# A change to a kernel

A Trainium2 kernel in Tile. Each change is traced through the code before it is run; then its result is given, and at the end why.

## The inputs

The reference program's inputs, by name, type and shape:

~~~text
x: float32 [8, 48, 48, 192]
L0_conv_in_proj_w: float32 [768, 192]
L0_conv_conv_w: float32 [384, 1, 3, 3]
L0_conv_conv_b: float32 [384]
L0_conv_x_proj_w: float32 [4, 44, 384]
L0_conv_dt_w: float32 [4, 384, 12]
L0_conv_dt_bias: float32 [4, 384]
L0_conv_A_logs: float32 [1536, 16]
L0_conv_Ds: float32 [1536]
L0_conv_ln_w: float32 [384]
L0_conv_ln_b: float32 [384]
L0_conv_out_proj_w: float32 [192, 384]
L1_conv_in_proj_w: float32 [4, 768, 192]
L1_conv_conv_w: float32 [4, 384, 1, 3]
L1_conv_conv_b: float32 [4, 384]
L1_conv_x_proj_w: float32 [4, 44, 384]
L1_conv_dt_proj_w: float32 [4, 384, 12]
L1_conv_dt_proj_b: float32 [4, 384]
L1_conv_A_log: float32 [4, 384, 16]
L1_conv_D_skip: float32 [4, 384]
L1_conv_out_proj_w: float32 [4, 192, 384]
~~~

## The kernel

This version passes the check below.

~~~python
from contextlib import ExitStack
import numpy as np
import concourse.bass as bass
import concourse.tile as tile
from concourse import mybir
from concourse.masks import make_identity
from concourse._compat import with_exitstack
F32 = mybir.dt.float32
AF = mybir.ActivationFunctionType
ALU = mybir.AluOpType
PSUM = bass.MemoryType.PSUM
DRAM = bass.MemoryType.DRAM
NIMG = 8
S = 48
L = S * S
C = 192
CP = 96
NM = 2
DI = 384
P = 128
NJ = 3
N = 16
R = 12
E = R + 2 * N
RT = 8
T = RT * S
NC = L // T
TB = T // P
NS = 2
NSEG = N * NJ
MID = (10, 26)
GROUP = 6
DIRECT = ((5, 11), (5, 11))
EVERY = (99, 6)
def mirrored(ap):
    (pstep, pnum), (step, num) = ap.ap
    return bass.AP(ap.tensor, ap.offset + (num - 1) * step, [(pstep, pnum), (-step, num)])
def rows(ap):
    return ap.rearrange("p (a b) -> p a b", b=S)
class Common:
    def __init__(self, ctx, tc):
        self.tc, self.nc = tc, tc.nc
        nc = self.nc
        self.const = ctx.enter_context(tc.tile_pool(name="const", bufs=1))
        self.ps_y = ctx.enter_context(tc.tile_pool(name="ps_y", bufs=1, space=PSUM))
        self.ps_b = ctx.enter_context(tc.tile_pool(name="ps_b", bufs=3, space=PSUM))
        self.ps_w = ctx.enter_context(tc.tile_pool(name="ps_w", bufs=1, space=PSUM))
        self.dram = ctx.enter_context(tc.tile_pool(name="dram", bufs=1, space=DRAM))
        self.bcd = ctx.enter_context(tc.tile_pool(name="bcd", bufs=3, space=DRAM))
        self.later = []
        self.free = [0, 1]
        self.ident = self.const.tile([P, P], F32, name="ident")
        make_identity(nc, self.ident)
        self.gmat = self.const.tile([CP, CP], F32, name="gmat")
        nc.gpsimd.memset(self.gmat, 1.0 / GROUP)
        g3 = self.gmat.rearrange("p (g c) -> p g c", c=GROUP)
        ng = CP // GROUP
        nc.gpsimd.affine_select(
            out=g3, in_=g3, compare_op=ALU.is_ge, fill=0.0,
            base=0, pattern=[[-GROUP, ng], [0, GROUP]], channel_multiplier=1,
        )
        nc.gpsimd.affine_select(
            out=g3, in_=g3, compare_op=ALU.is_ge, fill=0.0,
            base=GROUP - 1, pattern=[[GROUP, ng], [0, GROUP]], channel_multiplier=-1,
        )
    def tables(self):
        self.nc.scalar.preload_act_table_set("natural_log_exp_and_others")
    def bank(self, name):
        while not self.free:
            yield None
        k = self.free.pop(0)
        return self.ps_w.tile([P, 512], F32, tag=f"wk{k}", name=name), k
    def give(self, k):
        self.free.append(k)
    def negative_exp(self, a):
        self.nc.scalar.activation(a, a, AF.Exp)
        self.nc.vector.tensor_scalar(a, a, -1.0, None, ALU.mult)
    def diagonals(self, out, w):
        for i in range(w.shape[1]):
            self.nc.vector.tensor_scalar(out[:, i, :], self.ident, w[:, i : i + 1], None, ALU.mult)
    def group_norm(self, pool, st, scale, shift, eps):
        nc = self.nc
        mv = pool.tile([CP, NM, 2], F32, tag="gn_mv", name="gn_mv", bufs=2)
        for m in range(NM):
            nc.vector.bn_aggr(mv[:, m, :], st[:, m].rearrange("p c s -> p (c s)"))
        mean = pool.tile([CP, NM], F32, tag="gn_mean", name="gn_mean", bufs=2)
        ps, k = yield from self.bank("gn_ps")
        nc.tensor.matmul(ps[:CP, :NM], self.gmat, mv[:, :, 0], start=True, stop=True)
        yield 1, 2
        nc.vector.tensor_copy(mean, ps[:CP, :NM])
        d = pool.tile([CP, NM], F32, tag="gn_d", name="gn_d", bufs=2)
        nc.vector.tensor_tensor(d, mv[:, :, 0], mean, ALU.subtract)
        nc.vector.tensor_tensor(d, d, d, ALU.mult)
        nc.vector.tensor_tensor(d, d, mv[:, :, 1], ALU.add)
        yield 0, 2
        nc.tensor.matmul(ps[:CP, 2 * NM : 3 * NM], self.gmat, d, start=True, stop=True)
        yield 1, 2
        nc.vector.tensor_scalar(scale, ps[:CP, 2 * NM : 3 * NM], eps, None, ALU.add)
        self.give(k)
        nc.scalar.activation(scale, scale, AF.Sqrt)
        self.tables()
        yield 0, 2
        nc.vector.reciprocal(scale, scale)
        nc.vector.scalar_tensor_tensor(shift, mean, -1.0, scale, ALU.mult, ALU.mult)
        yield 0, 1
    def project(self, pool, pair):
        nc = self.nc
        dts = []
        bc = self.bcd.tile([2, N, T], F32, tag="bc", name="bc")
        bt = pool.tile([P, 2, TB, E], F32, tag="bt", name="bt", bufs=2)
        for i, item in enumerate(pair):
            wts = item["wts"]
            ps, k = yield from self.bank("xd_ps")
            psv = rows(ps[:E, :T])
            for j in range(NJ):
                nc.tensor.matmul(
                    psv, wts["xp"][:, j, :], item["u"](j), start=(j == 0), stop=(j == NJ - 1)
                )
                yield 1, j // (NJ - 1)
            xd = pool.tile([E, T], F32, tag="xd", name="xd", bufs=1)
            nc.scalar.copy(xd, ps[:E, :T])
            self.give(k)
            nc.sync.dma_start(bc[i], xd[R + N : E, :])
            yield 0, 2
            ps, k = yield from self.bank("bt_ps")
            for b in range(TB):
                nc.tensor.transpose(
                    ps[:, b * E : (b + 1) * E], xd[:, b * P : (b + 1) * P], self.ident[:E, :E]
                )
            yield 0.5, 1
            nc.scalar.copy(bt[:, i].rearrange("p b e -> p (b e)"), ps[:, : TB * E])
            self.give(k)
            while item["before"] and not item["before"].get("decayed"):
                yield None
            dt = pool.tile([P, NJ, T], F32, tag="dt", name="dt", bufs=3)
            dts.append(dt)
            for j in range(NJ):
                ps, k = yield from self.bank("dt_ps")
                nc.tensor.matmul(
                    ps[:, :T], wts["dtw"][:, j * P : (j + 1) * P], xd[:R, :], start=True, stop=True
                )
                yield 0.7, 1
                nc.vector.tensor_scalar(
                    dt[:, j, :], ps[:, :T], wts["dtb"][:, j : j + 1], None, ALU.add
                )
                self.give(k)
            item.update(bt=bt[:, i], bc=bc[i])
        yield 0, 1
        for item, dt in zip(pair, dts):
            nc.scalar.activation(dt, dt, AF.Softplus)
            item["dt"] = dt
        self.tables()
    def product(self, pool, item, j):
        if j == 0:
            item["du"] = pool.tile([P, NJ, T], F32, tag="du", name="du", bufs=2)
        self.nc.gpsimd.tensor_tensor(
            rows(item["du"][:, j, :]), rows(item["dt"][:, j, :]), item["u"](j), ALU.mult
        )
        item["multiplied"] = j == NJ - 1
    def turned(self, pool, item):
        nc, du = self.nc, item["du"]
        dtu = pool.tile([P, TB, DI], F32, tag="dtu", name="dtu", bufs=2)
        for b in range(TB):
            ps, k = yield from self.bank("du_ps")
            for j in range(NJ):
                nc.tensor.transpose(
                    ps[:, j * P : (j + 1) * P], du[:, j, b * P : (b + 1) * P], self.ident
                )
            yield 0.5, 1
            nc.scalar.copy(dtu[:, b, :], ps[:, :DI])
            self.give(k)
        item["dtu"] = dtu
    def spread(self, pool, bc, n):
        t = pool.tile([P, 2, T], F32, tag="cc", name="cc", bufs=3)
        row = bc[n : n + 2, :]
        src = bass.AP(row.tensor, row.offset, [(0, P), (1, 2 * T)])
        self.nc.sync.dma_start(t.rearrange("p n t -> p (n t)"), src)
        return t
    def stream(self, pool, items, direct, every, begin, decay, scan, finish, rate, held):
        nc = self.nc
        total = len(items) * NSEG
        das, bts, ccs, bps, hs = {}, {}, {}, {}, {}
        work = self.later
        state = dict(credit=0.0)
        def advance(s, until=None):
            state["credit"] = min(state["credit"] + rate, 2 * rate)
            tried = set()
            while "dt" not in until if until else state["credit"] > 0:
                able = [w for w in work if (until or w[1] <= s) and id(w) not in tried]
                if not able:
                    return
                w = min(able, key=lambda w: w[0])
                try:
                    did = next(w[2])
                except StopIteration:
                    work.remove(w)
                    continue
                if did is None:
                    tried.add(id(w))
                    continue
                tried.clear()
                state["credit"] -= did[0]
                w[1] = s + did[1]
        def decays(s):
            i, r = divmod(s, NSEG)
            n, j = divmod(r, NJ)
            item = items[i]
            if s % NS == 0:
                das[s // NS] = decay()
            a, views = das[s // NS]
            dst, src = views(a[:, s % NS, :], item["dt"][:, j, :])
            nc.scalar.activation(dst, src, AF.Exp, scale=item["A"][:, j, n : n + 1])
            item["decayed"] = r == NSEG - 1
        def fetch(s):
            i, r = divmod(s, NSEG)
            if r % (2 * NJ) == 0:
                ccs[i, r // (2 * NJ)] = self.spread(pool, items[i]["bc"], r // NJ)
        tiles = [(n, b) for n in range(N) if n not in direct for b in range(TB)]
        def weigh(s):
            i, r = divmod(s, NSEG)
            item = items[i]
            p, r = divmod(r, 2 * NJ)
            todo = [(n, b) for n in (2 * p, 2 * p + 1) if n not in direct for b in range(TB)]
            if r >= len(todo):
                return
            n, b = todo[r]
            if b == 0:
                bts[i, n] = pool.tile([P, TB, DI], F32, tag="bT", name="bT", bufs=3)
            to, of, by = bts[i, n][:, b, :], item["dtu"][:, b, :], item["bt"][:, b, R + n : R + n + 1]
            if tiles.index((n, b)) % every == every - 1:
                nc.gpsimd.tensor_tensor(to, of, by.to_broadcast((P, DI)), ALU.mult)
            else:
                nc.scalar.activation(to, of, AF.Copy, scale=by)
        def place(s):
            i, r = divmod(s, NSEG)
            n, j = divmod(r, NJ)
            item = items[i]
            bps[s] = ps = self.ps_b.tile([P, 512], F32, tag="b", name="b")
            for b in range(TB):
                if n in direct:
                    of = item["bt"][:, b, R + n : R + n + 1].to_broadcast((P, P))
                else:
                    of = bts[i, n][:, b, j * P : (j + 1) * P]
                nc.tensor.transpose(ps[:, b * P : (b + 1) * P], of, self.ident)
        def multiply(s):
            i, r = divmod(s, NSEG)
            n, j = divmod(r, NJ)
            if n in direct:
                b = bps[s][:, :T]
                nc.vector.tensor_tensor(b, b, items[i]["du"][:, j, :], ALU.mult)
        def gather(f):
            i, r = divmod(f * NS, NSEG)
            p, r = divmod(r // NS, NJ)
            cc, h = ccs[i, p], hs[f]
            c = cc if r == 1 else cc[:, r // 2, :].unsqueeze(1).to_broadcast((P, NS, T))
            nc.gpsimd.tensor_tensor(h, h, c, ALU.mult)
        def add(s):
            i, r = divmod(s, NSEG)
            n, j = divmod(r, NJ)
            item = items[i]
            if r == 0:
                item["sum"] = [
                    self.ps_y.tile([P, 512], F32, tag=f"y{b}", name="y") for b in range(TB)
                ]
            h = hs[s // NS]
            for b in range(TB):
                nc.tensor.matmul(
                    item["sum"][b][:, j * P : (j + 1) * P], h[:, s % NS, b * P : (b + 1) * P],
                    self.ident, is_transpose=True, skip_group_check=True,
                    start=(n == 0 and j == 0), stop=(n == N - 1 and j == NJ - 1),
                )
            if s % NS == NS - 1:
                del hs[s // NS]
        def leave(item):
            yt = pool.tile([P, TB, DI], F32, tag="yt", name="yt", bufs=1)
            for b in range(TB):
                nc.scalar.copy(yt[:, b, :], item["sum"][b][:, :DI])
            def y(j):
                ps, k = yield from self.bank("yb_ps")
                for b in range(TB):
                    nc.tensor.transpose(
                        ps[:, b * P : (b + 1) * P], yt[:, b, j * P : (j + 1) * P], self.ident
                    )
                yield 0.5, 1
                return ps[:, :T], k
            item["y"] = y
            return finish(item)
        def prepare(p):
            yield from begin(p)
            yield from self.project(pool, items[2 * p : 2 * p + 2])
        for i, item in enumerate(items):
            item["before"] = items[i - 3] if i >= 3 else None
        DECAY, WEIGH, FETCH, PLACE, ADD = 5, 8, 10, 2, 5
        for _ in prepare(0):
            pass
        for j in range(NJ):
            self.product(pool, items[0], j)
        for _ in self.turned(pool, items[0]):
            pass
        adds = []
        for s in range(-FETCH, total + ADD + 2):
            i, r = divmod(s, NSEG)
            if 0 <= s < total and i + 1 < len(items):
                if r == ADD + 2 and i % 2 == 0 and i + 2 < len(items):
                    work.append([s + NSEG + MID[1] - ADD - 6, s, prepare(i // 2 + 1)])
                at, odd = divmod(r - MID[i % 2], 2)
                if 0 <= at < NJ and not odd:
                    advance(s, items[i + 1])
                    self.product(pool, items[i + 1], at)
                elif at == NJ and not odd:
                    work.append([(i + 1) * NSEG - WEIGH - 1, s, self.turned(pool, items[i + 1])])
            if 0 <= s + FETCH < total:
                fetch(s + FETCH)
            if 0 <= s + WEIGH < total:
                weigh(s + WEIGH)
            if 0 <= s + DECAY < total:
                decays(s + DECAY)
            if 0 <= s + PLACE < total:
                place(s + PLACE)
            if 0 <= s < total:
                if r % NS == 0:
                    hs[s // NS] = pool.tile([P, NS, T], F32, tag="h", name="h", bufs=held)
                multiply(s)
                scan(items[i], r, hs[s // NS], das[s // NS][0], bps.pop(s))
                if r % NS == NS - 1:
                    das.pop(s // NS)
            if s > 0 and s % NS == 0 and s <= total:
                gather(s // NS - 1)
            if s >= 0:
                advance(s)
            if 0 <= s - ADD < total:
                adds.append(s - ADD)
            if i == 0 or not ADD <= r < ADD + 2:
                for at in adds[:2]:
                    add(at)
                del adds[:2]
            if r == ADD - 1 and i > 0:
                work.append([s + NSEG // 2, s + 3, leave(items[i - 1])])
        while work:
            s += 1
            advance(s)
@with_exitstack
def layer0(ctx, cm, x, x2, w, norm):
    tc, nc = cm.tc, cm.nc
    wp = ctx.enter_context(tc.tile_pool(name="l0_w", bufs=1))
    pool = ctx.enter_context(tc.tile_pool(name="l0_p", bufs=2))
    def load(name):
        t = wp.tile(list(w[name].shape), F32, name=f"l0_{name}")
        nc.scalar.dma_start(t, w[name])
        return t
    cw, cb, xp, dtw, dtb = [load(n) for n in ("conv_w", "conv_b", "xp", "dtw", "dtb")]
    A, D, lnw, lnb, wout = [load(n) for n in ("A", "D", "ln_w", "ln_b", "out")]
    cm.negative_exp(A)
    diag = wp.tile([P, NJ * 9, P], F32, name="l0_diag")
    cm.diagonals(diag, cw.rearrange("p j k -> p (j k)"))
    dsum = wp.tile([P, NJ], F32, name="l0_dsum")
    nc.vector.tensor_tensor(dsum, D[:, 0, :], D[:, 1, :], ALU.add)
    nc.vector.tensor_tensor(dsum, dsum, D[:, 2, :], ALU.add)
    nc.vector.tensor_tensor(dsum, dsum, D[:, 3, :], ALU.add)
    ones = wp.tile([P, P], F32, name="l0_ones")
    nc.gpsimd.memset(ones, 1.0 / DI)
    eps = wp.tile([P, 1], F32, name="l0_eps")
    nc.gpsimd.memset(eps, 1e-6)
    pad = wp.tile([P, S + 2, S + 2], F32, name="pad")
    nc.gpsimd.memset(pad, 0.0)
    u = wp.tile([P, NJ, L], F32, name="u")
    acc = wp.tile([P, NJ, L], F32, name="acc")
    carry = wp.tile([P, N * NJ], F32, name="carry")
    win = wp.tile(list(w["in"].shape), F32, name="l0_in")
    zs = [cm.dram.tile([P, NJ, L], F32, name=f"z{b}") for b in range(NIMG)]
    vs = [cm.dram.tile([P, NJ, L], F32, name=f"v{b}") for b in range(NIMG)]
    def piece(b, c):
        xc = pool.tile([CP, NM, T], F32, tag="xc", name="xc", bufs=4)
        nc.sync.dma_start(xc, x[b][:, :, c * T : (c + 1) * T])
        return xc
    stats, done = {}, set()
    def prologue(b):
        gn = pool.tile([CP, 2, NM], F32, tag="gn", name="gn", bufs=2)
        nc.sync.dma_start(win, w["in"])
        st = pool.tile([CP, NM, NC, 6], F32, tag="gn_st", name="gn_st", bufs=1)
        nxt = piece(b, 0)
        for c in range(NC):
            xc, nxt = nxt, piece(b, c + 1) if c + 1 < NC else None
            yield 0, 4
            for m in range(NM):
                nc.vector.bn_stats(st[:, m, c, :], xc[:, m, :])
        yield from cm.group_norm(pool, st, gn[:, 0], gn[:, 1], 1e-5)
        wb = pool.tile([P, 2 * NJ], F32, tag="wb", name="wb", bufs=1)
        ps, k = yield from cm.bank("wb_ps")
        for j in range(2 * NJ):
            for m in range(NM):
                nc.tensor.matmul(
                    ps[:, j : j + 1], win[:, m, j * P : (j + 1) * P], gn[:, 1, m : m + 1],
                    start=(m == 0), stop=(m == NM - 1),
                )
            yield 0.5, j // (2 * NJ - 1)
        nc.vector.tensor_copy(wb, ps[:, : 2 * NJ])
        cm.give(k)
        for m in range(NM):
            nc.scalar.activation(win[:, m, :], win[:, m, :], AF.Copy, scale=gn[:, 0, m : m + 1])
        for j in range(NJ):
            nxt = piece(b, 0)
            yield 0, 8
            for c in range(NC):
                xc, nxt = nxt, piece(b, c + 1) if c + 1 < NC else None
                for i in (j, NJ + j):
                    ps, k = yield from cm.bank("xi_ps")
                    for m in range(NM):
                        nc.tensor.matmul(
                            ps[:, :T], win[:, m, i * P : (i + 1) * P], xc[:, m, :],
                            start=(m == 0), stop=(m == NM - 1),
                        )
                        yield 1, m
                    if i < NJ:
                        nc.vector.tensor_scalar(
                            pad[:, 1 + c * RT : 1 + (c + 1) * RT, 1 : S + 1], rows(ps[:, :T]),
                            wb[:, i : i + 1], None, ALU.add,
                        )
                    else:
                        z = pool.tile([P, T], F32, tag="v", name="zv", bufs=2)
                        nc.scalar.activation(z, ps[:, :T], AF.Identity, bias=wb[:, i : i + 1])
                        nc.sync.dma_start(zs[b][:, j, c * T : (c + 1) * T], z)
                    cm.give(k)
            yield 0, 2
            for c in range(NC):
                ps, k = yield from cm.bank("cv_ps")
                for t in range(9):
                    ky, kx = divmod(t, 3)
                    nc.tensor.matmul(
                        rows(ps[:, :T]), diag[:, j * 9 + t, :],
                        pad[:, c * RT + ky : (c + 1) * RT + ky, kx : kx + S],
                        start=(t == 0), stop=(t == 8),
                    )
                    yield 1, t // 8
                v = pool.tile([P, T], F32, tag="v", name="v", bufs=2)
                nc.scalar.activation(v, ps[:, :T], AF.Identity, bias=cb[:, j : j + 1])
                cm.give(k)
                nc.sync.dma_start(vs[b][:, j, c * T : (c + 1) * T], v)
        done.add(b)
    def enter(b, part):
        q = slice(part * L // 3, (part + 1) * L // 3)
        if part == 0:
            assert b in done
            for i in range(3):
                qi = slice(i * L // 3, (i + 1) * L // 3)
                nc.sync.dma_start(u[:, :, qi], vs[b][:, :, qi])
            yield 0, 8
        nc.scalar.activation(u[:, :, q], u[:, :, q], AF.Silu)
        cm.tables()
        yield 0, 4
    def tail(b, c):
        cs = slice(c * T, (c + 1) * T)
        a = acc[:, :, cs]
        xr = piece(b, c)
        yield 0, 1
        ps, k = yield from cm.bank("mu_ps")
        for j in range(NJ):
            nc.tensor.matmul(ps[:, :T], ones, a[:, j, :], start=(j == 0), stop=(j == NJ - 1))
            yield 1, j // (NJ - 1)
        nc.vector.tensor_tensor(
            a, a, ps[:, :T].unsqueeze(1).to_broadcast((P, NJ, T)), ALU.subtract
        )
        cm.give(k)
        yield 0, 1
        sq = pool.tile([P, NJ, T], F32, tag="z", name="sq", bufs=1)
        nc.scalar.activation(sq, a, AF.Square)
        yield 0, 2
        ps, k = yield from cm.bank("var_ps")
        for j in range(NJ):
            nc.tensor.matmul(ps[:, :T], ones, sq[:, j, :], start=(j == 0), stop=(j == NJ - 1))
            yield 1, j // (NJ - 1)
        rs = sq[:, 0, :]
        nc.scalar.activation(rs, ps[:, :T], AF.Ln, bias=eps)
        cm.give(k)
        nc.scalar.activation(rs, rs, AF.Exp, scale=-0.5)
        yield 0, 2
        nc.vector.tensor_tensor(a, a, rs.unsqueeze(1).to_broadcast((P, NJ, T)), ALU.mult)
        yield 0, 1
        z = pool.tile([P, NJ, T], F32, tag="z", name="z", bufs=1)
        nc.sync.dma_start(z, zs[b][:, :, cs])
        for j in range(NJ):
            nc.scalar.activation(
                a[:, j, :], a[:, j, :], AF.Identity,
                bias=lnb[:, j : j + 1], scale=lnw[:, j : j + 1],
            )
        yield 0, 8
        yield 0, 1
        nc.scalar.activation(z, z, AF.Silu)
        cm.tables()
        yield 0, 2
        for j in range(NJ):
            nc.gpsimd.tensor_tensor(a[:, j, :], a[:, j, :], z[:, j, :], ALU.mult)
            yield 0, 2
        if c == 0:
            stats[b] = pool.tile([CP, NM, NC, 6], F32, tag="x2_st", name="x2_st", bufs=1)
        st = stats[b]
        for m in range(NM):
            ps, k = yield from cm.bank("o_ps")
            for j in range(NJ):
                nc.tensor.matmul(
                    ps[:CP, :T], wout[:, j, m * CP : (m + 1) * CP], a[:, j, :],
                    start=(j == 0), stop=(j == NJ - 1),
                )
                yield 1, j // (NJ - 1)
            nc.vector.tensor_tensor(xr[:, m, :], xr[:, m, :], ps[:CP, :T], ALU.add)
            cm.give(k)
            nc.vector.bn_stats(st[:, m, c, :], xr[:, m, :])
        nc.sync.dma_start(x2[b][:, :, cs], xr)
        if c == NC - 1:
            yield from cm.group_norm(pool, st, norm[:, b, 0], norm[:, b, 1], 1e-5)
        done.add((b, c))
    def seen(t, j, k, c):
        order = "p (h w) -> p h w" if k % 2 == 0 else "p (h w) -> p w h"
        return t[:, j, :].rearrange(order, w=S)[:, c * RT : (c + 1) * RT, :]
    items = []
    for b in range(NIMG):
        for k in range(4):
            rev = k >= 2
            order = range(NC - 1, -1, -1) if rev else range(NC)
            for n, c in enumerate(order):
                items.append(dict(
                    b=b, k=k, c=c, reverse=rev, start=(n == 0), last=(n == NC - 1), A=A[:, k],
                    wts=dict(xp=xp[:, k], dtw=dtw[:, k, :], dtb=dtb[:, k, :]),
                    u=lambda j, k=k, c=c: seen(u, j, k, c),
                ))
    per = 4 * NC
    def begin(p):
        b, i = divmod(2 * p, per)
        if i < NC:
            while p > 0 and not items[2 * p - 1].get("multiplied"):
                yield None
            yield from enter(b, i // 2)
    def decay():
        return pool.tile([P, NS, T], F32, tag="a", name="a", bufs=4), lambda a, dt: (a, dt)
    def scan(item, at, h, a, b):
        order = mirrored if item["reverse"] else (lambda v: v)
        if item["start"] and at == 0:
            nc.gpsimd.memset(carry, 0.0)
        s = at % NS
        nc.vector.tensor_tensor_scan(
            order(h[:, s, :]), order(a[:, s, :]), order(b[:, :T]),
            carry[:, at : at + 1], ALU.mult, ALU.add,
        )
        if s == NS - 1 and not item["last"]:
            nc.gpsimd.tensor_copy(
                carry[:, at + 1 - NS : at + 1], h[:, :, 0 if item["reverse"] else T - 1]
            )
    def finish(item):
        b, k, c, y = item["b"], item["k"], item["c"], item["y"]
        for j in range(NJ):
            yj, bank = yield from y(j)
            yj = rows(yj)
            a = seen(acc, j, k, c)
            if k == 0:
                nc.vector.scalar_tensor_tensor(
                    a, seen(u, j, k, c), dsum[:, j : j + 1], yj, ALU.mult, ALU.add
                )
            else:
                nc.vector.tensor_tensor(a, a, yj, ALU.add)
            cm.give(bank)
    tails = {}
    def closing(item):
        b, k, c = item["b"], item["k"], item["c"]
        if k == 0 and b > 0:
            while (b - 1, c) not in done:
                yield next(tails[b - 1], (0, 0))
        yield from finish(item)
        if k == 3 and item["last"]:
            tails[b] = meanwhile(b)
            cm.later.append([1e9, 0, tails[b]])
    def meanwhile(b):
        for c in range(NC):
            yield from tail(b, c)
        if b + 2 < NIMG:
            yield from prologue(b + 2)
    for _ in prologue(0):
        pass
    if NIMG > 1:
        cm.later.append([1e9, 0, prologue(1)])
    cm.stream(pool, items, DIRECT[0], EVERY[0], begin, decay, scan, closing, 0.55, 5)
@with_exitstack
def layer1_stage(ctx, cm, stage, src, x2, dst, w, norm):
    tc, nc = cm.tc, cm.nc
    wp = ctx.enter_context(tc.tile_pool(name=f"s{stage}_w", bufs=1))
    pool = ctx.enter_context(tc.tile_pool(name=f"s{stage}_p", bufs=2))
    def load(name):
        v = w[name]
        v = v[:, 2 * stage : 2 * stage + 2]
        t = wp.tile(list(v.shape), F32, name=f"s{stage}_{name}")
        nc.scalar.dma_start(t, v)
        return t
    win, cw, cb, xp, dtw, dtb = [load(n) for n in ("in", "conv_w", "conv_b", "xp", "dtw", "dtb")]
    A, D, wout = [load(n) for n in ("A", "D", "out")]
    cm.negative_exp(A)
    K = 3
    das = [wp.tile([P, NS, T], F32, name=f"s{stage}_da{i}") for i in range(6)]
    for da in das:
        nc.gpsimd.memset(da.rearrange("p n (s t) -> p (n s) t", t=S)[:, :, 0], 0.0)
    def lines(xn, m, d):
        r = rows(xn[:, m, :])
        if d == 0:
            return r
        part, seqs, (step, num) = r.ap
        return bass.AP(r.tensor, r.offset + (num - 1) * step, [part, seqs, (-step, num)])
    raws, xns = {}, {}
    def fetch(b):
        raws[b] = wp.tile([CP, NM, L], F32, tag="raw", name="raw")
        nc.sync.dma_start(raws[b], src[b])
    made, gated, finished = set(), set(), set()
    def inputs(p):
        b, c = divmod(p, NC)
        xn = xns[p % 2] = pool.tile([CP, NM, T], F32, tag="xn", name="xn", bufs=2)
        for m in range(NM):
            to = rows(xn[:, m, :])
            of = raws[b][:, m, :].rearrange("p (b a) -> p a b", a=S)[:, c * RT : (c + 1) * RT, :]
            if stage == 0:
                nc.scalar.activation(
                    to, of, AF.Identity,
                    scale=norm[:, b, 0, m : m + 1], bias=norm[:, b, 1, m : m + 1],
                )
            else:
                nc.scalar.copy(to, of)
        if c == NC - 1 and b + 1 < NIMG:
            fetch(b + 1)
        yield 0, 2
        for d in range(2):
            while 2 * p + d >= 5 and 2 * p + d - 5 not in finished:
                yield None
            u = pool.tile([P, NJ, T], F32, tag="u", name="u", bufs=5)
            for j in range(NJ):
                ps, bank = yield from cm.bank("xi_ps")
                for m in range(NM):
                    nc.tensor.matmul(
                        rows(ps[:, :T]), win[:, d, m, j * P : (j + 1) * P], lines(xn, m, d),
                        start=(m == 0), stop=(m == NM - 1),
                    )
                    yield 1, m
                uj, xi = rows(u[:, j, :]), rows(ps[:, :T])
                nc.scalar.activation(
                    uj, xi, AF.Identity, scale=cw[:, d, K - 1, j : j + 1], bias=cb[:, d, j : j + 1]
                )
                yield 0, 1
                for t in range(1, K):
                    nc.vector.scalar_tensor_tensor(
                        uj[:, :, t:], xi[:, :, : S - t], cw[:, d, K - 1 - t, j : j + 1], uj[:, :, t:],
                        ALU.mult, ALU.add,
                    )
                cm.give(bank)
            items[2 * p + d].update(own=u, u=lambda j, u=u: rows(u[:, j, :]))
        made.add(p)
    def gates(p):
        for d in range(2):
            while p > 1 and 2 * p - 3 not in finished:
                yield None
            items[2 * p + d]["z"] = z = pool.tile([P, NJ, T], F32, tag="z", name="z", bufs=4)
            for j in range(NJ):
                ps, bank = yield from cm.bank("z_ps")
                for m in range(NM):
                    nc.tensor.matmul(
                        rows(ps[:, :T]), win[:, d, m, DI + j * P : DI + (j + 1) * P],
                        lines(xns[p % 2], m, d), start=(m == 0), stop=(m == NM - 1),
                    )
                    yield 1, m
                nc.scalar.copy(z[:, j, :], ps[:, :T])
                cm.give(bank)
        gated.add(p)
    def begin(p):
        if p == 0:
            yield from inputs(0)
        else:
            while p not in made or p - 1 not in gated:
                yield None
        yield 0, 1
        for d in range(2):
            nc.scalar.activation(items[2 * p + d]["own"], items[2 * p + d]["own"], AF.Silu)
            if p > 0:
                silu_z(2 * p - 2 + d)
        due = (2 * p + 1) * NSEG - 4
        cm.later.append([due, 0, gates(p)])
        if p + 1 < len(items) // 2:
            cm.later.append([due, 0, inputs(p + 1)])
        yield 0, 4
    def silu_z(i):
        nc.scalar.activation(items[i]["z"], items[i]["z"], AF.Silu)
        items[i]["gate"] = items[i]["z"]
    turn = [0]
    def decay():
        da = das[turn[0] % len(das)]
        turn[0] += 1
        return da, lambda a, dt: (rows(a)[:, :, 1:], rows(dt)[:, :, 1:])
    def scan(item, at, h, a, b):
        s = at % NS
        nc.vector.tensor_tensor_scan(h[:, s, :], a[:, s, :], b[:, :T], 0.0, ALU.mult, ALU.add)
    def finish(item):
        b, d, c, y, u = (item[n] for n in ("b", "d", "c", "y", "own"))
        p = b * NC + c
        if p + 1 == len(items) // 2 and d == 0:
            while p not in gated:
                yield None
            silu_z(2 * p)
            silu_z(2 * p + 1)
        while "gate" not in item:
            yield None
        z = item["gate"]
        cs = slice(c * T, (c + 1) * T)
        for j in range(NJ):
            yj, bank = yield from y(j)
            nc.vector.scalar_tensor_tensor(
                u[:, j, :], u[:, j, :], D[:, d, j : j + 1], yj, ALU.mult, ALU.add
            )
            cm.give(bank)
            yield 0, 1
            nc.gpsimd.tensor_tensor(z[:, j, :], z[:, j, :], u[:, j, :], ALU.mult)
        if d == 0:
            finished.add(2 * p)
            return
        yield 0, 2
        both = (item["other"]["z"], z)
        o = pool.tile([CP, NM, T], F32, tag="o", name="o", bufs=1)
        if stage == 1:
            nc.sync.dma_start(o, x2[b][:, :, cs])
        for m in range(NM):
            ps, bank = yield from cm.bank("o_ps")
            for e in range(2):
                for j in range(NJ):
                    nc.tensor.matmul(
                        ps[:CP, :T], wout[:, e, j, m * CP : (m + 1) * CP], both[e][:, j, :],
                        start=(e == 0 and j == 0), stop=(e == 1 and j == NJ - 1),
                    )
                    yield 1, int(e == 1 and j == NJ - 1)
            if stage == 0:
                nc.scalar.copy(o[:, m, :], ps[:CP, :T])
            else:
                nc.vector.tensor_tensor(o[:, m, :], o[:, m, :], ps[:CP, :T], ALU.add)
            cm.give(bank)
        nc.sync.dma_start(dst[b][:, :, cs], o)
        finished.add(2 * p + 1)
    items = []
    for b in range(NIMG):
        for c in range(NC):
            for d in range(2):
                items.append(dict(
                    b=b, d=d, c=c, A=A[:, d], wts=dict(xp=xp[:, d], dtw=dtw[:, d, :], dtb=dtb[:, d, :])
                ))
            items[-1]["other"] = items[-2]
    fetch(0)
    cm.stream(pool, items, DIRECT[1], EVERY[1], begin, decay, scan, finish, 0.58, 7)
@with_exitstack
def whole(ctx, tc, x, out, w0, w1):
    cm = Common(ctx, tc)
    x2 = [cm.dram.tile([CP, NM, L], F32, name=f"x2_{b}") for b in range(NIMG)]
    xw = [cm.dram.tile([CP, NM, L], F32, name=f"xw_{b}") for b in range(NIMG)]
    norm = cm.const.tile([CP, NIMG, 2, NM], F32, name="norm")
    with tc.manual_schedule(engines=None):
        layer0(cm, [x[b] for b in range(NIMG)], x2, w0, norm)
        layer1_stage(cm, 0, x2, None, xw, w1, norm)
        layer1_stage(cm, 1, xw, x2, [out[b] for b in range(NIMG)], w1, norm)
def laid_out(a):
    def inner(v):
        v = v.reshape(*v.shape[:-1], NJ, P)
        return np.moveaxis(v, -1, 0)
    def model(v):
        v = v.reshape(*v.shape[:-2], NM, CP, v.shape[-1])
        return np.moveaxis(v, -2, 0)
    t = {}
    t["x"] = a["x"].reshape(NIMG, L, NM, CP).transpose(0, 3, 2, 1)
    g = lambda n: a["L0_conv_" + n]
    t["w0_in"] = model(g("in_proj_w").T)
    t["w0_conv_w"] = np.moveaxis(inner(g("conv_w").reshape(DI, 9).T), 1, 2)
    t["w0_conv_b"] = inner(g("conv_b"))
    t["w0_xp"] = np.moveaxis(inner(g("x_proj_w")), 2, 3)
    t["w0_dtw"] = g("dt_w").transpose(2, 0, 1)
    t["w0_dtb"] = inner(g("dt_bias"))
    t["w0_A"] = np.moveaxis(inner(g("A_logs").reshape(4, DI, N).transpose(0, 2, 1)), 2, 3)
    t["w0_D"] = inner(g("Ds").reshape(4, DI))
    t["w0_ln_w"] = inner(g("ln_w"))
    t["w0_ln_b"] = inner(g("ln_b"))
    t["w0_out"] = np.moveaxis(inner(g("out_proj_w")), 1, 2)
    g = lambda n: a["L1_conv_" + n]
    t["w1_in"] = model(g("in_proj_w").transpose(0, 2, 1))
    t["w1_conv_w"] = inner(g("conv_w").reshape(4, DI, 3).transpose(0, 2, 1))
    t["w1_conv_b"] = inner(g("conv_b"))
    t["w1_xp"] = np.moveaxis(inner(g("x_proj_w")), 2, 3)
    t["w1_dtw"] = g("dt_proj_w").transpose(2, 0, 1)
    t["w1_dtb"] = inner(g("dt_proj_b"))
    t["w1_A"] = np.moveaxis(inner(g("A_log").transpose(0, 2, 1)), 2, 3)
    t["w1_D"] = inner(g("D_skip"))
    t["w1_out"] = np.moveaxis(inner(g("out_proj_w")), 2, 3)
    return {k: np.ascontiguousarray(v) for k, v in t.items()}
def kernel(**inputs):
    import concourse.bacc as _bacc
    from concourse.bass_utils import run_bass_kernel_spmd as _run
    t = laid_out({k: np.asarray(v) for k, v in inputs.items()})
    nc = _bacc.Bacc("TRN2", target_bir_lowering=False, num_devices=1)
    aps = {
        k: nc.dram_tensor(f"in_{k}", v.shape, mybir.dt.from_np(v.dtype), kind="ExternalInput").ap()
        for k, v in t.items()
    }
    out = nc.dram_tensor("out_0", (NIMG, CP, NM, L), F32, kind="ExternalOutput").ap()
    w0 = {k[3:]: v for k, v in aps.items() if k.startswith("w0_")}
    w1 = {k[3:]: v for k, v in aps.items() if k.startswith("w1_")}
    with tile.TileContext(nc) as tc:
        whole(tc, aps["x"], out, w0, w1)
    r = _run(nc, [{f"in_{k}": v for k, v in t.items()}], core_ids=[0])
    y = r.results[0]["out_0"]
    return y.transpose(0, 3, 2, 1).reshape(NIMG, S, S, C)
~~~

## The check

Each version is built for the chip and then run in the instruction-level simulator with its race detector on. The run must end, and the outputs must be finite and agree with the reference within bounds. A version can fail by a data race, a semaphore race, a deadlock, NaN or inf, wrong values, a read of memory that it has not written, or a refusal by the build. The simulator fills memory that was never written with NaN and refuses most reads of bytes that still belong to an earlier tile. Tile gives a tile its slot at its first write; tiles of one tag take their slots in the order in which the code first writes them, while other ready work may be reordered; a deadlock over slots is found when the kernel is built.

## Change 1, to the kernel above

~~~diff
--- before.py
+++ after.py
@@ -31,7 +31,7 @@
 MID = (10, 26)
 GROUP = 6
 DIRECT = ((5, 11), (5, 11))
-EVERY = (99, 6)
+EVERY = (99, 5)
 def mirrored(ap):
     (pstep, pnum), (step, num) = ap.ap
     return bass.AP(ap.tensor, ap.offset + (num - 1) * step, [(pstep, pnum), (-step, num)])
@@ -334,6 +334,13 @@
                 for at in adds[:2]:
                     add(at)
                 del adds[:2]
+            if "diag" in items[min(i, len(items) - 1)] and 0 <= r - 2 * ADD < NJ * TB and i < len(items):
+                j, b = divmod(r - 2 * ADD, TB)
+                nc.tensor.matmul(
+                    items[i]["sum"][b][:, j * P : (j + 1) * P],
+                    items[i]["own"][:, j, b * P : (b + 1) * P], items[i]["diag"][:, j, :],
+                    start=False, stop=False, skip_group_check=True,
+                )
             if r == ADD - 1 and i > 0:
                 work.append([s + NSEG // 2, s + 3, leave(items[i - 1])])
         while work:
@@ -398,6 +405,14 @@
         cm.give(k)
         for m in range(NM):
             nc.scalar.activation(win[:, m, :], win[:, m, :], AF.Copy, scale=gn[:, 0, m : m + 1])
+        pads = [pad] * NJ
+        if b == 0:
+            spare = acc.rearrange("p j l -> p (j l)")[:, : 2 * (S + 2) ** 2]
+            nc.gpsimd.memset(spare, 0.0)
+            pads[1:] = [
+                spare[:, i * (S + 2) ** 2 : (i + 1) * (S + 2) ** 2].rearrange("p (a b) -> p a b", b=S + 2)
+                for i in range(2)
+            ]
         for j in range(NJ):
             nxt = piece(b, 0)
             yield 0, 8
@@ -413,7 +428,7 @@
                         yield 1, m
                     if i < NJ:
                         nc.vector.tensor_scalar(
-                            pad[:, 1 + c * RT : 1 + (c + 1) * RT, 1 : S + 1], rows(ps[:, :T]),
+                            pads[j][:, 1 + c * RT : 1 + (c + 1) * RT, 1 : S + 1], rows(ps[:, :T]),
                             wb[:, i : i + 1], None, ALU.add,
                         )
                     else:
@@ -421,6 +436,8 @@
                         nc.scalar.activation(z, ps[:, :T], AF.Identity, bias=wb[:, i : i + 1])
                         nc.sync.dma_start(zs[b][:, j, c * T : (c + 1) * T], z)
                     cm.give(k)
+            if b == 0:
+                continue
             yield 0, 2
             for c in range(NC):
                 ps, k = yield from cm.bank("cv_ps")
@@ -436,12 +453,38 @@
                 nc.scalar.activation(v, ps[:, :T], AF.Identity, bias=cb[:, j : j + 1])
                 cm.give(k)
                 nc.sync.dma_start(vs[b][:, j, c * T : (c + 1) * T], v)
+        if b == 0:
+            for j in range(1, NJ):
+                to = rows(u[:, j, :])
+                for t in range(9):
+                    of = pads[j][:, t // 3 : t // 3 + S, t % 3 : t % 3 + S]
+                    if t == 0:
+                        nc.vector.tensor_scalar(
+                            to, of, cw[:, j, 0:1], cb[:, j : j + 1], ALU.mult, ALU.add
+                        )
+                    else:
+                        nc.vector.scalar_tensor_tensor(
+                            to, of, cw[:, j, t : t + 1], to, ALU.mult, ALU.add
+                        )
+            for c in range(NC):
+                ps, k = yield from cm.bank("cv_ps")
+                for t in range(9):
+                    nc.tensor.matmul(
+                        rows(ps[:, :T]), diag[:, t, :],
+                        pad[:, c * RT + t // 3 : (c + 1) * RT + t // 3, t % 3 : t % 3 + S],
+                        start=(t == 0), stop=(t == 8),
+                    )
+                    yield 1, t // 8
+                nc.scalar.activation(
+                    u[:, 0, c * T : (c + 1) * T], ps[:, :T], AF.Identity, bias=cb[:, 0:1]
+                )
+                cm.give(k)
         done.add(b)
     def enter(b, part):
         q = slice(part * L // 3, (part + 1) * L // 3)
         if part == 0:
             assert b in done
-            for i in range(3):
+            for i in range(3 if b else 0):
                 qi = slice(i * L // 3, (i + 1) * L // 3)
                 nc.sync.dma_start(u[:, :, qi], vs[b][:, :, qi])
             yield 0, 8
@@ -491,7 +534,7 @@
         for j in range(NJ):
             nc.gpsimd.tensor_tensor(a[:, j, :], a[:, j, :], z[:, j, :], ALU.mult)
             yield 0, 2
-        if c == 0:
+        if b not in stats:
             stats[b] = pool.tile([CP, NM, NC, 6], F32, tag="x2_st", name="x2_st", bufs=1)
         st = stats[b]
         for m in range(NM):
@@ -506,9 +549,9 @@
             cm.give(k)
             nc.vector.bn_stats(st[:, m, c, :], xr[:, m, :])
         nc.sync.dma_start(x2[b][:, :, cs], xr)
-        if c == NC - 1:
-            yield from cm.group_norm(pool, st, norm[:, b, 0], norm[:, b, 1], 1e-5)
         done.add((b, c))
+    def statistics(b):
+        yield from cm.group_norm(pool, stats[b], norm[:, b, 0], norm[:, b, 1], 1e-5)
     def seen(t, j, k, c):
         order = "p (h w) -> p h w" if k % 2 == 0 else "p (h w) -> p w h"
         return t[:, j, :].rearrange(order, w=S)[:, c * RT : (c + 1) * RT, :]
@@ -565,12 +608,21 @@
             while (b - 1, c) not in done:
                 yield next(tails[b - 1], (0, 0))
         yield from finish(item)
-        if k == 3 and item["last"]:
+        if k == 3 and item["last"] and b < NIMG - 1:
             tails[b] = meanwhile(b)
             cm.later.append([1e9, 0, tails[b]])
+        elif k == 3 and item["last"]:
+            for half in range(2):
+                cm.later.append([1e9, half, ending(range(half, NC, 2))])
+    def ending(chunks):
+        for c in chunks:
+            yield from tail(NIMG - 1, c)
+        if all((NIMG - 1, c) in done for c in range(NC)):
+            yield from statistics(NIMG - 1)
     def meanwhile(b):
         for c in range(NC):
             yield from tail(b, c)
+        yield from statistics(b)
         if b + 2 < NIMG:
             yield from prologue(b + 2)
     for _ in prologue(0):
@@ -579,21 +631,24 @@
         cm.later.append([1e9, 0, prologue(1)])
     cm.stream(pool, items, DIRECT[0], EVERY[0], begin, decay, scan, closing, 0.55, 5)
 @with_exitstack
-def layer1_stage(ctx, cm, stage, src, x2, dst, w, norm):
+def layer1(ctx, cm, x2, xw, dst, w, norm):
     tc, nc = cm.tc, cm.nc
-    wp = ctx.enter_context(tc.tile_pool(name=f"s{stage}_w", bufs=1))
-    pool = ctx.enter_context(tc.tile_pool(name=f"s{stage}_p", bufs=2))
+    wp = ctx.enter_context(tc.tile_pool(name="l1_w", bufs=1))
+    pool = ctx.enter_context(tc.tile_pool(name="l1_p", bufs=2))
+    per = NIMG * NC
     def load(name):
-        v = w[name]
-        v = v[:, 2 * stage : 2 * stage + 2]
-        t = wp.tile(list(v.shape), F32, name=f"s{stage}_{name}")
-        nc.scalar.dma_start(t, v)
+        t = wp.tile(list(w[name].shape), F32, name=f"l1_{name}")
+        nc.scalar.dma_start(t, w[name])
         return t
-    win, cw, cb, xp, dtw, dtb = [load(n) for n in ("in", "conv_w", "conv_b", "xp", "dtw", "dtb")]
-    A, D, wout = [load(n) for n in ("A", "D", "out")]
+    def part(name, v):
+        t = wp.tile(list(v.shape), F32, tag=f"l1_{name}", name=f"l1_{name}")
+        nc.sync.dma_start(t, v)
+        return t
+    cb, cw, dtb, A, D, wout = [load(n) for n in ("conv_b", "conv_w", "dtb", "A", "D", "out")]
     cm.negative_exp(A)
     K = 3
-    das = [wp.tile([P, NS, T], F32, name=f"s{stage}_da{i}") for i in range(6)]
+    own = {}
+    das = [wp.tile([P, NS, T], F32, name=f"l1_da{i}") for i in range(6)]
     for da in das:
         nc.gpsimd.memset(da.rearrange("p n (s t) -> p (n s) t", t=S)[:, :, 0], 0.0)
     def lines(xn, m, d):
@@ -603,16 +658,22 @@
         part, seqs, (step, num) = r.ap
         return bass.AP(r.tensor, r.offset + (num - 1) * step, [part, seqs, (-step, num)])
     raws, xns = {}, {}
-    def fetch(b):
-        raws[b] = wp.tile([CP, NM, L], F32, tag="raw", name="raw")
-        nc.sync.dma_start(raws[b], src[b])
+    def place_of(p):
+        stage, i = divmod(p, per)
+        return (stage, *divmod(i, NC))
+    def fetch(stage, b):
+        raws[stage, b] = wp.tile([CP, NM, L], F32, tag="raw", name="raw")
+        nc.sync.dma_start(raws[stage, b], xw[b] if stage else x2[b])
     made, gated, finished = set(), set(), set()
     def inputs(p):
-        b, c = divmod(p, NC)
+        stage, b, c = place_of(p)
+        if p % per == 0:
+            for d in range(2):
+                own["u", d] = part(f"u{d}", w["in"][:, 2 * stage + d, :, :DI])
         xn = xns[p % 2] = pool.tile([CP, NM, T], F32, tag="xn", name="xn", bufs=2)
         for m in range(NM):
             to = rows(xn[:, m, :])
-            of = raws[b][:, m, :].rearrange("p (b a) -> p a b", a=S)[:, c * RT : (c + 1) * RT, :]
+            of = raws[stage, b][:, m, :].rearrange("p (b a) -> p a b", a=S)[:, c * RT : (c + 1) * RT, :]
             if stage == 0:
                 nc.scalar.activation(
                     to, of, AF.Identity,
@@ -620,8 +681,8 @@
                 )
             else:
                 nc.scalar.copy(to, of)
-        if c == NC - 1 and b + 1 < NIMG:
-            fetch(b + 1)
+        if c == NC - 1 and p + 1 < 2 * per:
+            fetch(*place_of(p + 1)[:2])
         yield 0, 2
         for d in range(2):
             while 2 * p + d >= 5 and 2 * p + d - 5 not in finished:
@@ -631,24 +692,30 @@
                 ps, bank = yield from cm.bank("xi_ps")
                 for m in range(NM):
                     nc.tensor.matmul(
-                        rows(ps[:, :T]), win[:, d, m, j * P : (j + 1) * P], lines(xn, m, d),
+                        rows(ps[:, :T]), own["u", d][:, m, j * P : (j + 1) * P], lines(xn, m, d),
                         start=(m == 0), stop=(m == NM - 1),
                     )
                     yield 1, m
                 uj, xi = rows(u[:, j, :]), rows(ps[:, :T])
                 nc.scalar.activation(
-                    uj, xi, AF.Identity, scale=cw[:, d, K - 1, j : j + 1], bias=cb[:, d, j : j + 1]
+                    uj, xi, AF.Identity, scale=cw[:, 2 * stage + d, K - 1, j : j + 1],
+                    bias=cb[:, 2 * stage + d, j : j + 1],
                 )
                 yield 0, 1
                 for t in range(1, K):
                     nc.vector.scalar_tensor_tensor(
-                        uj[:, :, t:], xi[:, :, : S - t], cw[:, d, K - 1 - t, j : j + 1], uj[:, :, t:],
-                        ALU.mult, ALU.add,
+                        uj[:, :, t:], xi[:, :, : S - t], cw[:, 2 * stage + d, K - 1 - t, j : j + 1],
+                        uj[:, :, t:], ALU.mult, ALU.add,
                     )
                 cm.give(bank)
             items[2 * p + d].update(own=u, u=lambda j, u=u: rows(u[:, j, :]))
         made.add(p)
     def gates(p):
+        stage, b, c = place_of(p)
+        if p % per == 0:
+            for d in range(2):
+                own["z", d] = part(f"z{d}", w["in"][:, 2 * stage + d, :, DI:])
+            yield 0, 4
         for d in range(2):
             while p > 1 and 2 * p - 3 not in finished:
                 yield None
@@ -657,7 +724,7 @@
                 ps, bank = yield from cm.bank("z_ps")
                 for m in range(NM):
                     nc.tensor.matmul(
-                        rows(ps[:, :T]), win[:, d, m, DI + j * P : DI + (j + 1) * P],
+                        rows(ps[:, :T]), own["z", d][:, m, j * P : (j + 1) * P],
                         lines(xns[p % 2], m, d), start=(m == 0), stop=(m == NM - 1),
                     )
                     yield 1, m
@@ -665,6 +732,20 @@
                 cm.give(bank)
         gated.add(p)
     def begin(p):
+        stage, b, c = place_of(p)
+        if p % per == 0:
+            own["xp"] = part("xp", w["xp"][:, 2 * stage : 2 * stage + 2])
+            own["dtw"] = part("dtw", w["dtw"][:, 2 * stage : 2 * stage + 2])
+            own["diag"] = pool.tile([P, 2, NJ, P], F32, tag="diag", name="l1_diag", bufs=2)
+            for d in range(2):
+                cm.diagonals(own["diag"][:, d], D[:, 2 * stage + d])
+        for d in range(2):
+            items[2 * p + d].update(
+                diag=own["diag"][:, d], A=A[:, 2 * stage + d],
+                wts=dict(
+                    xp=own["xp"][:, d], dtw=own["dtw"][:, d], dtb=dtb[:, 2 * stage + d],
+                ),
+            )
         if p == 0:
             yield from inputs(0)
         else:
@@ -692,8 +773,8 @@
         s = at % NS
         nc.vector.tensor_tensor_scan(h[:, s, :], a[:, s, :], b[:, :T], 0.0, ALU.mult, ALU.add)
     def finish(item):
-        b, d, c, y, u = (item[n] for n in ("b", "d", "c", "y", "own"))
-        p = b * NC + c
+        p, d, y = item["p"], item["d"], item["y"]
+        stage, b, c = place_of(p)
         if p + 1 == len(items) // 2 and d == 0:
             while p not in gated:
                 yield None
@@ -705,12 +786,8 @@
         cs = slice(c * T, (c + 1) * T)
         for j in range(NJ):
             yj, bank = yield from y(j)
-            nc.vector.scalar_tensor_tensor(
-                u[:, j, :], u[:, j, :], D[:, d, j : j + 1], yj, ALU.mult, ALU.add
-            )
+            nc.vector.tensor_tensor(z[:, j, :], z[:, j, :], yj, ALU.mult)
             cm.give(bank)
-            yield 0, 1
-            nc.gpsimd.tensor_tensor(z[:, j, :], z[:, j, :], u[:, j, :], ALU.mult)
         if d == 0:
             finished.add(2 * p)
             return
@@ -724,7 +801,7 @@
             for e in range(2):
                 for j in range(NJ):
                     nc.tensor.matmul(
-                        ps[:CP, :T], wout[:, e, j, m * CP : (m + 1) * CP], both[e][:, j, :],
+                        ps[:CP, :T], wout[:, 2 * stage + e, j, m * CP : (m + 1) * CP], both[e][:, j, :],
                         start=(e == 0 and j == 0), stop=(e == 1 and j == NJ - 1),
                     )
                     yield 1, int(e == 1 and j == NJ - 1)
@@ -733,18 +810,14 @@
             else:
                 nc.vector.tensor_tensor(o[:, m, :], o[:, m, :], ps[:CP, :T], ALU.add)
             cm.give(bank)
-        nc.sync.dma_start(dst[b][:, :, cs], o)
+        nc.sync.dma_start((dst if stage else xw)[b][:, :, cs], o)
         finished.add(2 * p + 1)
     items = []
-    for b in range(NIMG):
-        for c in range(NC):
-            for d in range(2):
-                items.append(dict(
-                    b=b, d=d, c=c, A=A[:, d], wts=dict(xp=xp[:, d], dtw=dtw[:, d, :], dtb=dtb[:, d, :])
-                ))
-            items[-1]["other"] = items[-2]
-    fetch(0)
-    cm.stream(pool, items, DIRECT[1], EVERY[1], begin, decay, scan, finish, 0.58, 7)
+    for p in range(2 * per):
+        items += [dict(p=p, d=0), dict(p=p, d=1)]
+        items[-1]["other"] = items[-2]
+    fetch(0, 0)
+    cm.stream(pool, items, DIRECT[1], EVERY[1], begin, decay, scan, finish, 0.6, 7)
 @with_exitstack
 def whole(ctx, tc, x, out, w0, w1):
     cm = Common(ctx, tc)
@@ -753,8 +826,7 @@
     norm = cm.const.tile([CP, NIMG, 2, NM], F32, name="norm")
     with tc.manual_schedule(engines=None):
         layer0(cm, [x[b] for b in range(NIMG)], x2, w0, norm)
-        layer1_stage(cm, 0, x2, None, xw, w1, norm)
-        layer1_stage(cm, 1, xw, x2, [out[b] for b in range(NIMG)], w1, norm)
+        layer1(cm, x2, xw, [out[b] for b in range(NIMG)], w1, norm)
 def laid_out(a):
     def inner(v):
         v = v.reshape(*v.shape[:-1], NJ, P)
~~~

### Trace

**Step 1. Hunks in order.**
- `EVERY` becomes (99, 5): more layer 1 weigh tiles go to GpSimd.
- `stream`: a plain matmul adds `own × diag` into `item["sum"][b]` (banks y0 to y2).
- `prologue(0)`: three pads (`pad` plus two in `acc`), the convolution written straight to `u`, and no `vs[0]`.
- `enter`: the loads are skipped for b = 0.
- `tail`: the `x2_st` tile is made on `b not in stats`. Group norm moves to `statistics`.
- `closing`: the last image gets two generators `ending(range(half, NC, 2))`, both in `cm.later`.
- `layer1`: both stages form one stream, with tags `l1_u*`, `l1_z*`, `l1_xp`, `l1_dtw`, `diag`. The gate multiplies `yj` directly. Rate is 0.6.

**Step 2. EVERY.** `tiles` has 14·3 = 42 entries, so indices 4, 9, …, 39 go to GpSimd, 8 of them. Inputs and output are SBUF pool tiles, which GpSimd may touch. Nothing else changes.

**Step 3. Diagonal matmul: are its columns already begun?** T = 384, TB = 3, so it runs at r = 10…18. For i > 0 adds pause at r = 5 and 6; r = 7 emits 0 and 1, r = 8 emits 2 and 3, r = 9 emits 4, r = 10 emits 5. All of n = 0, j = 0..2 precede r = 10, so the only `start=True` (n = 0, j = 0, per bank) is past and the bits are set. The PSUM page of the Trainium skill says that a matmul without `first_mm` adds where the bit is set, and that fp32 transposes set it. The last trip, r = 18, gives j = 2, b = 2. Output is [t, d'] = u[d', t]·D[d'], the transposed layout that `leave` turns back. `i < len(items)` excludes the tail, and at negative s, r is 38..47, out of range.

**Step 4. Is `own` alive and activated?** Silu on `own` is emitted by `begin`, before `product`. The u slot of item i is reused only after `i in finished`, later than r = 18. The new gate `z * yj` equals the old z·(uD + y). One operand is PSUM and the output is SBUF, legal on VectorE.

**Step 5. prologue(0).** The spare takes 2·2500 = 5000 of the 6912 elements in `acc`, zeroed first. Trips j = 0, 1, 2 fill `pads[j]`, interior only. Taps t = 0..8 read `t//3, t%3`, the offsets of the old loop. `cw` is [P, 3, 9], so `cw[:, j, t:t+1]` is right. Column 0 uses `diag[:, t, :]` and `pad`. All of `u` is written: j = 1, 2 by Vector, j = 0 by six chunks. `enter(0, …)` then applies Silu without a load. `acc` is overwritten by k = 0, ordered by tile dependencies. `vs[0]` has neither writer nor reader.

**Step 6. layer1 renames.** Weights `own["u", d]` are made in `inputs(0)` and `inputs(48)`, `own["z", d]` in `gates`, and `xp`, `dtw`, `diag` in `begin`, before `project`. At p = 48, `inputs(47)` is complete because `begin(47)` waited for `made`; `gates(47)` is complete because `begin(48)` waited for `gated`. `D[:, 2*stage+d]` is [P, 3], fitting `diagonals`. `fetch(1, 0)` reads `xw[0]`, stored long before. This closes.

**Step 7. layer1 space in bytes.**
- Parts 12288 + 1056 + 3072, A 768, wout 9216, diag 6144: 32544.
- das and raw 36864: 69408.
- bt 4224, xd 1536, dt 13824: 88992.
- du, dtu, cc 27648: 116640.
- bT 13824, h 21504, yt 4608: 156576.
- u 23040, z 18432: 198048.
- xn 6144, o 3072: 207264.
- const 1024 and small loads 288: 208576.

The limit is about 208 KiB, so it fits with about 4416 to spare.

**Step 8. Two `ending` generators: which tags do they share?** `xc` has 4 buffers and needs 2. `x2_st` is one shared tile. Tag `z` has `bufs=1` and holds both `sq` (with `rs = sq[:, 0, :]`) and `z`. Do two live uses overlap in the written order?

Take A (chunk 0) and B (chunk 1), time 0 at the append, credit 1.1 at time 1, rate 0.55:
- 0: both issue `piece`.
- 1 to 3: A's three `mu` matmuls.
- 5: A subtracts; B's first `mu` matmul.
- 7: A writes `sq`; B's second `mu`.
- 9 to 12: A's `var` matmuls.
- 14: A's Ln and Exp; B's third `mu`.
- 16: A multiplies by `rs`, ending `sq_A`; B subtracts.
- 17: A makes `z`, issues `nc.sync.dma_start(z, zs[b][:, :, cs])`, then `yield 0, 8`. B is able at 17 and emits `nc.scalar.activation(sq, a, AF.Square)`, the next tile of tag `z`.
- 25 and later: A passes its two yields, then emits `activation(z, z, AF.Silu)` and the three GpSimd multiplies, the last readers of `z_A`.

So `sq_B` is first written, in code order, before the last accesses of `z_A`.

**Step 9. Does that depend on the starting credit?** A idles at least 8 steps holding `z`, and B needs at most three matmuls, about 6 steps, to reach its Square. If B were already past it, `sq_B` would be live when `z_A` is made. Either way the single slot is wanted twice.

**Step 10. Does it lock?** `sq_B` can take the slot only once `z_A` is released, which needs Silu on `z_A`. That Silu is on ScalarE, behind B's Square in program order. ScalarE's queue is strict FIFO by the Trainium skill's PSUM page. Square waits on the slot, the slot on the GpSimd multiplies, those on Silu, and Silu on Square: a cycle. If the scheduler could hoist the Silu, the cycle would open, since Silu needs only the finished DMA and no PSUM bank. `tc.manual_schedule(engines=None)` encloses both layers and its definition is not printed. The surrounding code points to kept order: `while ... not in finished: yield None` before `u` and `z`, and the `decayed` guard before `dt`, hold back allocation until the old tile's last use is written. Nothing guards tag `z` between the two endings.

**Step 11. Remaining places.** `statistics(NIMG - 1)` runs only in whichever ending finishes last, since the `all(...)` check directly follows its `done.add`. Earlier images keep one tail at a time, so their `z` uses are sequential.

**Step 12. Weighing.** Values, bits, shapes and space close. The outstanding fault is the single-buffer tag `z` shared by two interleaved tails of the last image, which forms a slot cycle if ScalarE's written order is kept. The forecast is a deadlock over slots, found when the kernel is built. The doubt is whether ready work may overtake on ScalarE.

Verdict before the run: it deadlocks (chance of passing: 36 in 100).

### Result

The version deadlocked.

~~~text
DeadlockException: Deadlock detected!
Tile sq_134369 (needed by I-134370, InstActivation from kernel.py::509) is waiting for a slot of tag 'z' of pool 'l0_p' (bufs=1); all of that tag's slots are held by z_134364.
If the tiles on a line above must be live at the same time, raise bufs= for their tag or give some of them another tag.
  line 874, in kernel: with tile.TileContext(nc) as tc:
~~~

## Trying a fix

Steps 8 to 10 found this: `sq_134369` is B's Square output, and `z_134364`, holding the only slot of tag `z` in `l0_p`, is A's gate. Each ending needs its own scratch; in the last tails `u` is dead, and its `cs` columns have the right shape.

~~~diff
--- before.py
+++ after.py
@@ -506,5 +506,5 @@
         cm.give(k)
         yield 0, 1
-        sq = pool.tile([P, NJ, T], F32, tag="z", name="sq", bufs=1)
+        sq = u[:, :, cs] if b == NIMG - 1 else pool.tile([P, NJ, T], F32, tag="z", name="sq", bufs=1)
         nc.scalar.activation(sq, a, AF.Square)
         yield 0, 2
@@ -520,5 +520,5 @@
         nc.vector.tensor_tensor(a, a, rs.unsqueeze(1).to_broadcast((P, NJ, T)), ALU.mult)
         yield 0, 1
-        z = pool.tile([P, NJ, T], F32, tag="z", name="z", bufs=1)
+        z = u[:, :, cs] if b == NIMG - 1 else pool.tile([P, NJ, T], F32, tag="z", name="z", bufs=1)
         nc.sync.dma_start(z, zs[b][:, :, cs])
         for j in range(NJ):
~~~

The last image's tails take no slot of tag `z`, and their chunks are disjoint in `u`, whose last scan and `finish` readers are already written. Within a chunk `z` overwrites `sq` only after the multiply by `rs`. No space is added: layer 0 totals about 210784 of about 212,800 bytes, so a second 4608-byte slot would not fit. `xc` needs two of four slots. The remaining risk is a fault in the merged layer 1 that the deadlock hid. Chance of passing: 85 in 100.

The patched version passed the check.

The run confirms that `u` can serve as scratch and that merged layer 1 holds beside it in the check; no hunk is proven alone, and the patched version was not run on a chip. The patch cures the fault: both endings still interleave, and nothing of the change is given up. "whose last scan" is inexact: layer 0's `scan` never reads `u`; `project`, `product` and `finish` at `k == 0` do.

## Why change 1 failed

A tile gets a single slot only when the tile holding it is released, after that tile's last use. So nothing that the release waits for, neither a use of the old tile nor work that such a use depends on, may stand behind the next tile's first write on an engine that keeps the written order. Here the last uses are multiplies on GpSimd, not on ScalarE; they wait for the Silu, which ScalarE has behind the Square. The rule comes from the check's terms and the message. Before the change, `meanwhile` ran one `tail` at a time per image, which kept that order for `sq` and `z`.

On a chip. The build stops while the instructions are being ordered, so no program exists and nothing reaches a chip.

The trace in hindsight. The forecast was right, by the right cause. Steps 8 to 10 decided it; recounting the credits gives the same times, with Square and the making of `z` both at 17.

Step 7 is false in "bt 4224": `[P, 2, TB, E]` is 2·3·44·4 = 1056 bytes, and `bufs=2` gives 2112. Its "208576" becomes about 206,500, and "4416 to spare" becomes about 6,300; the conclusion that it fits stands.

Step 10 rested on `manual_schedule(engines=None)`, whose definition is not printed. The result settles that doubt: the Silu was not moved ahead of the Square to free the slot. The patched version passed with both endings still interleaved, which bears out that the shared slot was the fault.

To carry over. When one generator that uses a single-buffered tag is split into two that interleave, write out their yields together. Where one first writes a tile of that tag before the other has written its tile's last use, check whether a use still to come, or work that it depends on, stands behind that first write on an engine that keeps the written order. If so, the slot is never released.
